# Multi-head cross attention with output projection, residual and layer norm

A Trainium2 kernel in raw Bass, and a series of changes to it. Each change is traced through the code, then its result is given.

The kernel runs 32 steps, one pair of heads each, over 8 batches of 256 rows. Tensor forms the query, score, context and output products from high and low parts; Scalar makes the high parts and exponentials; Vector makes masked scores, reciprocals of the row sums, low parts and the layer norm but for its inverse deviation; Pool makes that, normalises probabilities and makes further low parts. For steps 0 to 29 Vector transposes the probabilities in 32 by 32 squares and Sync carries them through `scratch` into one of two `pT_raw` buffers. Steps 30 and 31 are transposed on Tensor into `gL_bank` and `gU_bank` instead. Every order between engines rests on explicit semaphore counts, such as two `pT_split` increments per step when the low parts of the transposed probabilities are ready.

## The inputs

The reference program's inputs, by name, type and shape:

~~~text
x: float32 [8, 256, 256]
ctx_768: float32 [8, 256, 192]
mask_BxS2_if1: int32 [8, 256]
L0_xattn_Wq: float32 [256, 2048]
L0_xattn_Wk: float32 [192, 2048]
L0_xattn_Wv: float32 [192, 2048]
L0_xattn_Wo: float32 [2048, 256]
L0_xattn_gamma: float32 [256]
L0_xattn_beta: float32 [256]
~~~

## The kernel

This version passes the check below. Parts that the changes do not touch are left out, as marked.

~~~python
from contextlib import ExitStack
import numpy as np
import concourse.bass as bass
from concourse import mybir
F32 = mybir.dt.float32
F32R = mybir.dt.float32r
I32 = mybir.dt.int32
ALU = mybir.AluOpType
ACT = mybir.ActivationFunctionType
P = 128
B = 8
S = 256
KV = 256
H = 8
D = 256
DI = 256
DL = 192
EPS = 1e-5
SCALE = 1.0 / D ** 0.5
UP = DL - P
PAIRS = H // 2
STEPS = B * PAIRS
QT = S // P
KT = KV // P
IT = DI // P
DT = D // P
PW = 2 * P + 2 * UP
MASKED = -3.0e38
WARMING = 4
LAG = 3
OUT_LAG = LAG + 1
SQ = 32
SQUARES = KV // SQ
ROWS = P // SQ
EARLY = 5
def attention_kernel(nc, xT, x, ctxT, ctx, mask, wqT, wkT, wvT, wo, gamma, beta, out, scratch):
    es = ExitStack()
    with es:
        def sb(name, shape, dt=F32):
            return es.enter_context(nc.sbuf_tensor(name, shape, dt))
        def bank(name, shape):
            return es.enter_context(nc.psum_tensor(name, shape, F32))
        def sem(name):
            return es.enter_context(nc.semaphore(name))
# ... lines 45 to 98 left out
        y_last = probs[0][:, 0:QT, :]
        def g_tiles(t):
            if isinstance(t, int) and t < EARLY:
                return tuple(g_early[:, n] for n in range(3))
            return gL_hi[:], gL_lo[:], gU[:]
# ... lines 104 to 111 left out
        def fold_C_banks(j):
            n = (0, 1, 1, 0)[j]
            return fold_banks[2 * n], fold_banks[2 * n + 1]
        pT_banks = [gL_bank, gU_bank]
        def places(name, t):
            if not (isinstance(t, int) and t == STEPS - 2):
                return {"tL": (tL_bank, tL_hi[:], tL_lo[:]),
                        "tU": (tU_bank, tU_hi[:], tU_lo[:])}[name]
            return {"tL": (score_bank[0], xT_hi[:], xT_lo[:]),
                    "tU": (score_bank[1], gU[:, 0, :], gU[:, 1, :])}[name]
        def output(t, q):
            if q == 0 and isinstance(t, int) and t >= STEPS - PAIRS:
                return spare_bank[:].rearrange("p a c -> p (a c)")[:, 0:DI]
            return out_bank[:, q, :]
# ... lines 126 to 180 left out
        def batch_of(src, b):
            if isinstance(b, int):
                return src[b]
            return src[bass.ds(b, 1)].rearrange("o p a c -> p (o a) c")
        @block.sync
        def _(sp):
            def load_xT(b):
                sp.dma_start(xT_raw[:], batch_of(xT, b)).then_inc(xT_in, 16)
            def load_ctxT(b):
                sp.dma_start(ctxT_raw[:], batch_of(ctxT, b)).then_inc(ctxT_in, 16)
            def load_ctx(b):
                sp.dma_start(ctx_raw[:], batch_of(ctx, b)).then_inc(ctx_in, 16)
            def load_x_res(b):
                sp.dma_start(x_res[:], batch_of(x, b)).then_inc(x_res_in, 16)
            def load_mask(b):
                src = mask[b:b + 1] if isinstance(b, int) else mask[bass.ds(b, 1)]
                sp.dma_start(mask_raw[:], src.broadcast_to((P, KV))).then_inc(mask_in, 16)
            def store_out(b):
                sp.wait_ge(y_out_done, QT * b + QT)
                sp.dma_start(batch_of(out, b), y[:]).then_inc(out_stored, 16)
# ... lines 201 to 221 left out
            def load_ahead(b):
                sp.wait_ge(xT_split, b)
                load_xT(b)
                sp.wait_ge(ctxT_split, b)
                load_ctxT(b)
                sp.wait_ge(mask_lowered, b)
                load_mask(b)
            def load_ctx_ahead(b):
                sp.wait_ge(ctx_split, 2 * b)
                load_ctx(b)
            def load_residual(b):
                sp.wait_ge(out_bank_read, b + 1)
                load_x_res(b)
            def carry_squares(t, j, raw_free=True):
                sp.wait_ge(squares_done, 2 * t + 2)
                sp.dma_start(scratch[j].rearrange("i c k jj r -> (i c) (k jj r)"),
                             squares[:].rearrange("p s n r -> p (s n r)")).then_inc(squares_stored, 16)
                sp.wait_ge(squares_stored, 16 * t + 16)
                if raw_free:
                    sp.wait_ge(pT_split, 2 * (t - 2) + 2)
                for jj in range(ROWS):
                    sp.dma_start(pT_raw[j % 2][SQ * jj:SQ * (jj + 1)].rearrange("c k i n r -> c k i (n r)"),
                                 scratch[j][:, :, :, jj, :].rearrange("i c k r -> c k i r")).then_inc(pT_in[j % 2], 16)
            load_ahead(1)
            carry_squares(0, 0, raw_free=False)
            carry_squares(1, 1, raw_free=False)
            carry_squares(2, 2)
            carry_squares(3, 3)
            load_ctx_ahead(1)
            carry_squares(4, 0)
            with sp.Fori(1, B - 1) as b:
                load_ahead(b + 1)
                carry_squares(PAIRS * b + 1, 1)
                carry_squares(PAIRS * b + 2, 2)
                carry_squares(PAIRS * b + 3, 3)
                load_ctx_ahead(b + 1)
                load_residual(b)
                carry_squares(PAIRS * b + 4, 0)
                store_out(b - 1)
            carry_squares(STEPS - 3, 1)
            load_residual(B - 1)
            store_out(B - 2)
            for q in range(QT):
                sp.wait_ge(y_out_done, QT * (B - 1) + 1 + q)
                sp.dma_start(out[B - 1][:, q, :], y_last[:, q, :]).then_inc(out_stored, 16)
            sp.wait_ge(out_stored, 16 * (B + QT))
        @block.tensor
        def _(pe):
            def split_products(into, pairs, first=True, last=True, shared=False):
                for n, (stationary, moving) in enumerate(pairs):
                    ins = nc.tensor.matmul(into, stationary, moving, start=first and n == 0,
                                           stop=last and n == len(pairs) - 1, skip_group_check=shared)
                return ins
            def fold_A(h):
                if h < 2:
                    pe.wait_ge(q_head_in[h], 32)
                elif h % 2 == 0:
                    pe.wait_ge(q_weights_in[h // 2], 32)
                if h >= len(fold_banks):
                    pe.wait_ge(A_split, 2 * (h - len(fold_banks)) + 2)
                dst = fold_banks[h % len(fold_banks)][:].rearrange("p a c -> p (a c)")
                for i in range(IT):
# ... lines 284 to 288 left out
            def fold_C(j):
                pe.wait_ge(o_weights_in[j], 32)
                if j == 0:
                    pe.wait_ge(A_split, 2 * H)
                if j >= 2:
                    pe.wait_ge(C_split, 2 * (PAIRS - 1 - j) + 2)
                lower, upper = fold_C_banks(j)
                for hh in range(2):
# ... lines 297 to 308 left out
            def query_products(t, j, b):
                if j == 0:
                    pe.wait_ge(xT_split, b + 1)
                col = j * PW
                def tile(into, at):
                    pairs = []
                    for i in range(IT):
                        hi, lo = A_hi[:, i, at:at + P], A_lo[:, i, at:at + P]
                        pairs += [(hi, xT_hi[:, i, :]), (hi, xT_lo[:, i, :]), (lo, xT_hi[:, i, :])]
                    return split_products(into, pairs)
                tile(gU_bank[:, 0, :], col + 2 * P).then_inc(g_product, 1)
                tile(gL_bank[:, 0, :], col)
                tile(gL_bank[:, 1, :], col + P).then_inc(g_product, 1)
            def scores(t, j, b, heads=(0, 1)):
                L_hi, L_lo, U = g_tiles(t)
                if j == 0:
                    pe.wait_ge(ctxT_split, b + 1)
                for hh in heads:
                    if hh == 0:
                        pe.wait_ge(g_hi_done, 3 * t + 3)
                        pe.wait_ge(g_split, 3 * t + 2)
                    for q in range(QT):
                        rows = slice(q * P, (q + 1) * P)
                        hi, lo, up = L_hi[:, hh, rows], L_lo[:, hh, rows], U[:, hh, rows]
                        split_products(score_bank[hh][:, q, :],
                                       [(up, ctxT_hi[:, 1, :]), (up, ctxT_lo[:, 1, :]),
                                        (hi, ctxT_hi[:, 0, :]), (hi, ctxT_lo[:, 0, :])], last=False)
                        if hh == 0 and q == 0:
                            pe.wait_ge(g_split, 3 * t + 3)
                        ins = split_products(score_bank[hh][:, q, :], [(lo, ctxT_hi[:, 0, :])], first=False)
                    ins.then_inc(scores_done, 1)
            def transposes(t):
                for hh in range(2):
                    pe.wait_ge(probs_done, 2 * t + 1 + hh)
                    if t == STEPS - 1:
                        pe.wait_ge(pT_split, 2 * t - 1 + hh)
                    for k in range(KT):
                        for q in range(QT):
                            ins = nc.tensor.transpose(pT_banks[hh][:, k, q * P:(q + 1) * P],
                                                      probs[t % 2][:, hh * QT + q, k * P:(k + 1) * P],
                                                      ident[:])
                    ins.then_inc(pT_done, 1)
            def context_products(t, j, b):
                if j == 0:
                    pe.wait_ge(C_split, 2 * (PAIRS - 1))
                    pe.wait_ge(ctx_split, 2 * b + 2)
                hi, lo, tL, tU = pT_hi[j % 2], pT_lo[j % 2], places("tL", t)[0], places("tU", t)[0]
                def halves(into, stationary, moving, first=False, last=False):
                    if isinstance(t, int) and t == 0:
                        return split_products(into[:], [(stationary, moving)], first=first, last=last)
                    for hh in range(2):
                        ins = split_products(into[:, hh, :], [(stationary, moving[:, hh, :])],
                                             first=first and hh == 0, last=last, shared=True)
                    return ins
                pe.wait_ge(pT_hi_done, 2 * t + 2)
                if isinstance(t, int) and t == STEPS - 1:
                    for k in range(KT):
                        halves(tU, ctxU[:, k, :], hi[:, k], first=k == 0)
                    pe.wait_ge(pT_split, 2 * t + 2)
                    for k in range(KT):
                        upper = halves(tU, ctxU[:, k, :], lo[:, k], last=k == KT - 1)
                    upper.then_inc(t_product, 1)
                    for k in range(KT):
                        halves(tL, ctxL_hi[:, k, :], hi[:, k], first=k == 0)
                        halves(tL, ctxL_lo[:, k, :], hi[:, k])
                        lower = halves(tL, ctxL_hi[:, k, :], lo[:, k], last=k == KT - 1)
                    lower.then_inc(t_product, 1)
                    return
                for k in range(KT):
                    halves(tL, ctxL_hi[:, k, :], hi[:, k], first=k == 0)
                    halves(tL, ctxL_lo[:, k, :], hi[:, k])
                if isinstance(t, int) and STEPS - 4 <= t < STEPS - 2:
                    pe.wait_ge(tU_summed, 2 * t)
                for k in range(KT):
                    halves(tU, ctxU[:, k, :], hi[:, k], first=k == 0)
                by_squares = not (isinstance(t, int) and t >= STEPS - 2)
                for k in range(KT):
                    pe.wait_ge(pT_split, 2 * t + (k + 1 if by_squares else 2))
                    end = k == KT - 1
                    lower = halves(tL, ctxL_hi[:, k, :], lo[:, k], last=end)
                    if end:
                        lower.then_inc(t_product, 1)
                    upper = halves(tU, ctxU[:, k, :], lo[:, k], last=end)
                upper.then_inc(t_product, 1)
            def output_lower(t, j, b, q):
                _, L_hi, L_lo = places("tL", t)
                own = isinstance(t, int) and t >= STEPS - PAIRS
                if j == 0 and q == (1 if own else 0):
                    pe.wait_ge(out_bank_read, b + 1)
                if j == 0:
                    pe.wait_ge(C_split, 2 * PAIRS)
                pe.wait_ge(t_split, 2 * t + 1)
                rows = slice(q * P, (q + 1) * P)
                pairs = []
# ... lines 403 to 406 left out
            def output_upper(t, j, q):
                _, U_hi, U_lo = places("tU", t)
                pe.wait_ge(t_split, 2 * t + 2)
                rows = slice(q * P, (q + 1) * P)
                hi, lo = U_hi[:, rows], U_lo[:, rows]
                pairs = [(hi, CU_hi[:, j]), (hi, CU_lo[:, j]), (lo, CU_hi[:, j])]
                return split_products(output(t, q), pairs, first=False, last=j == PAIRS - 1, shared=True)
            def output_lowers(t, j, b):
                for q in range(QT):
                    output_lower(t, j, b, q)
            def output_uppers(t, j):
                for q in range(QT):
                    ins = output_upper(t, j, q)
                ins.then_inc(out_product, 1)
            def output_products(t, j, b):
                output_lowers(t, j, b)
                output_uppers(t, j)
            def step(t, j, b, folds=()):
                jb, bb = (j - LAG) % PAIRS, b - 1 if j < LAG else b
                ja, ba = (j + 1) % PAIRS, b + 1 if j == PAIRS - 1 else b
                scores(t, j, b)
                query_products(t + 1, ja, ba)
                if not (isinstance(t, int) and t < OUT_LAG):
                    output_products(t - OUT_LAG, j, b - 1)
                for pair in folds:
                    fold_C(pair)
                if not (isinstance(t, int) and t < LAG):
                    context_products(t - LAG, jb, bb)
            pe.wait_ge(zeros_made, 1)
            for _ in range(WARMING):
                nc.tensor.matmul(score_bank[0][:, 0, :], zeros[:, 0:P], zeros[:], start=True, stop=True)
            for h in range(H - 2):
                fold_A(h)
            pe.wait_ge(A_split, 4)
            query_products(0, 0, 0)
            for h in range(H - 2, H):
# ... lines 443 to 445 left out
            for t in range(PAIRS, PAIRS + 2):
                step(t, t % PAIRS, t // PAIRS)
            with pe.Fori(1, B - 1) as b:
                step(PAIRS * b + 2, 2, b)
                step(PAIRS * b + 3, 3, b)
                step(PAIRS * b + 4, 0, b + 1)
                step(PAIRS * b + 5, 1, b + 1)
            step(STEPS - 2, 2, B - 1)
            scores(STEPS - 1, 3, B - 1)
            output_lowers(STEPS - 5, 3, B - 2)
            context_products(STEPS - 4, 0, B - 1)
            output_uppers(STEPS - 5, 3)
            pe.wait_ge(constants, 3)
            transposes(STEPS - 2)
            output_lowers(STEPS - 4, 0, B - 1)
            context_products(STEPS - 3, 1, B - 1)
            output_uppers(STEPS - 4, 0)
            transposes(STEPS - 1)
            output_lowers(STEPS - 3, 1, B - 1)
            context_products(STEPS - 2, 2, B - 1)
            output_uppers(STEPS - 3, 1)
            context_products(STEPS - 1, 3, B - 1)
            output_products(STEPS - 2, 2, B - 1)
            for q in range(QT):
                output_lower(STEPS - 1, 3, B - 1, q)
                output_upper(STEPS - 1, 3, q).then_inc(out_product, 1)
        @block.scalar
        def _(act):
            def hi_part(dst, src):
                return nc.scalar.activation(dst, src, ACT.Copy)
            def A_hi_part(h):
                act.wait_ge(A_product, h + 1)
                src = fold_banks[h % len(fold_banks)][:].rearrange("p a c -> p (a c)")[:, 0:IT * DL] \
                    .rearrange("p (i f) -> p i f", i=IT)
                low = (h // 2) * PW + (h % 2) * P
                up = (h // 2) * PW + 2 * P + (h % 2) * UP
                hi_part(A_hi[:, :, low:low + P], src[:, :, 0:P]).then_inc(A_hi_done, 1)
                hi_part(A_hi[:, :, up:up + UP], src[:, :, P:DL]).then_inc(A_hi_done, 1)
            def C_hi_part(j):
                lower, upper = fold_C_banks(j)
                act.wait_ge(C_product, 2 * j + 1)
                hi_part(CL_hi[:, 2 * j:2 * j + 2, :], lower[:]).then_inc(C_hi_done, 1)
                act.wait_ge(C_product, 2 * j + 2)
                hi_part(CU_hi[:, j, :], upper[:, 0, :]).then_inc(C_hi_done, 1)
            def ctxT_hi_part(b):
                act.wait_ge(ctxT_in, 16 * b + 16)
                hi_part(ctxT_hi[:], ctxT_raw[:]).then_inc(ctxT_hi_done, 1)
            def gU_hi_part(t):
                act.wait_ge(g_product, 2 * t + 1)
                U = g_tiles(t)[2]
                hi_part(U[0:UP, 0, :], gU_bank[0:UP, 0, :]).then_inc(g_hi_done, 1)
                hi_part(U[UP:P, 1, :], gU_bank[UP:P, 0, :]).then_inc(g_hi_done, 1)
            def gL_hi_part(t):
                act.wait_ge(g_product, 2 * t + 2)
                hi_part(g_tiles(t)[0], gL_bank[:]).then_inc(g_hi_done, 1)
            def exponentials(t, j, heads=(0, 1)):
                if not (isinstance(t, int) and t < 2):
                    act.wait_ge(squares_done, 2 * (t - 1))
                for n in [QT * hh + q for hh in heads for q in range(QT)]:
                    act.wait_ge(max_done, 4 * t + 1 + n)
                    nc.scalar.activation(probs[j % 2][:, n, :], neg_scores[:, n, :], ACT.Exp,
                                         bias=neg_max[:, n:n + 1], scale=-1.0,
                                         accum_out=row_sum[:, n:n + 1]).then_inc(exp_done, 1)
            def xT_hi_part(b):
                act.wait_ge(xT_in, 16 * b + 16)
                hi_part(xT_hi[:], xT_raw[:]).then_inc(xT_hi_done, 1)
            def pT_hi_part(t, j):
                if isinstance(t, int) and t >= STEPS - 2:
                    for hh in range(2):
                        act.wait_ge(pT_done, 2 * (t - STEPS + 2) + 1 + hh)
                        hi_part(pT_hi[j % 2][:, :, hh, :], pT_banks[hh][:]).then_inc(pT_hi_done, 1)
                    return
                act.wait_ge(pT_in[j % 2], 16 * ROWS // 2 * (t - j % 2) + 16 * ROWS)
                for k in range(KT):
                    hi_part(pT_hi[j % 2][:, k].rearrange("p hh (q i r) -> p (hh q) i r", q=QT, i=ROWS),
                            pT_raw[j % 2][:, k].rearrange("p i n r -> p n i r")).then_inc(pT_hi_done, 1)
            def ctx_hi_part(b):
                act.wait_ge(ctx_in, 16 * b + 16)
                lower, upper = ctx_raw[:, :, 0:P], ctx_raw[:, :, P:DL]
                hi_part(ctxL_hi[:], lower).then_inc(ctx_hi_done, 1)
                hi_part(ctxU[:, :, 0:UP], upper).then_inc(ctx_hi_done, 1)
            def tL_hi_part(t, nth=1):
                act.wait_ge(t_product, 2 * t + nth)
                L_bank, L_hi, _ = places("tL", t)
                hi_part(L_hi, L_bank[:]).then_inc(t_hi_done, 1)
            def tU_move(t, nth=2):
                act.wait_ge(t_product, 2 * t + nth)
                U_bank = places("tU", t)[0]
                nc.scalar.activation(tU_moved[0:UP, :], U_bank[UP:P, 0, :], ACT.Copy).then_inc(tU_share_moved, 1)
                nc.scalar.activation(tU_moved[UP:P, :], U_bank[0:UP, 1, :], ACT.Copy).then_inc(tU_share_moved, 1)
            def t_hi_part(t):
                tL_hi_part(t)
                tU_move(t)
            def tU_hi_part(t):
                act.wait_ge(tU_summed, 2 * t + 2)
                if isinstance(t, int) and STEPS - 4 <= t < STEPS - 2:
                    act.wait_ge(out_product, t)
                hi_part(places("tU", t)[1], tU[:]).then_inc(t_hi_done, 1)
            def step(t, j, b, folds=()):
                before = not (isinstance(t, int) and t < OUT_LAG)
                if before:
                    t_hi_part(t - OUT_LAG)
                if j == PAIRS - 1 and not (isinstance(t, int) and t < PAIRS):
                    ctx_hi_part(b)
                exponentials(t, j, heads=[0])
                if before:
                    tU_hi_part(t - OUT_LAG)
                exponentials(t, j, heads=[1])
                if j == PAIRS - 1:
                    ctxT_hi_part(b + 1)
                gU_hi_part(t + 1)
                gL_hi_part(t + 1)
                if j == 2 and not (isinstance(b, int) and b == B - 1):
                    xT_hi_part(b + 1)
                if isinstance(t, int) and t == 1:
                    ctx_hi_part(b)
                if not (isinstance(t, int) and t < LAG - 1):
                    pT_hi_part(t - LAG + 1, (j - LAG + 1) % PAIRS)
                for pair in folds:
                    C_hi_part(pair)
            for h in range(2):
                tiles = slice(h * DT, (h + 1) * DT)
                act.dma_start(wq_raw[:, tiles], wqT[:, tiles]).then_inc(q_head_in[h], 16)
            A_hi_part(0)
            A_hi_part(1)
# ... lines 571 to 606 left out
        def _(dve):
            def waited():
                dve.sem_inc(waits_passed, 1)
            def lo_part(dst, whole, hi):
                return nc.vector.tensor_tensor(dst, whole, hi.bitcast(F32), ALU.subtract)
            def A_lo_part(h):
                src = fold_banks[h % len(fold_banks)][:].rearrange("p a c -> p (a c)")[:, 0:IT * DL] \
                    .rearrange("p (i f) -> p i f", i=IT)
                low = (h // 2) * PW + (h % 2) * P
                up = (h // 2) * PW + 2 * P + (h % 2) * UP
                dve.wait_ge(A_hi_done, 2 * h + 2)
                lo_part(A_lo[:, :, low:low + P], src[:, :, 0:P], A_hi[:, :, low:low + P]).then_inc(A_split, 1)
                lo_part(A_lo[:, :, up:up + UP], src[:, :, P:DL], A_hi[:, :, up:up + UP]).then_inc(A_split, 1)
            def C_lo_part(j):
                lower, upper = fold_C_banks(j)
                dve.wait_ge(C_hi_done, 2 * j + 1)
                lo_part(CL_lo[:, 2 * j:2 * j + 2, :], lower[:], CL_hi[:, 2 * j:2 * j + 2, :]).then_inc(C_split, 1)
                dve.wait_ge(C_hi_done, 2 * j + 2)
                lo_part(CU_lo[:, j, :], upper[:, 0, :], CU_hi[:, j, :]).then_inc(C_split, 1)
            def lower_mask(b):
                dve.wait_ge(mask_in, 16 * b + 16)
                nc.vector.tensor_scalar(mask_low[:], mask_raw[:], 0, MASKED, ALU.is_equal,
                                        ALU.mult).then_inc(mask_lowered, 1)
            def finish_mask(b):
                dve.wait_ge(mask_lowered, b + 1)
                nc.vector.tensor_scalar(mask_bias[:], mask_low[:], 4.0, None, ALU.mult).then_inc(mask_ready, 1)
            def gU_lo_part(t, hh):
                dve.wait_ge(g_hi_done, 3 * t + 1 + hh)
                own, other = (slice(0, UP), slice(UP, P))[::1 if hh == 0 else -1]
                U = g_tiles(t)[2]
                lo_part(U[other, hh, :], gU_bank[own, 0, :], U[own, hh, :]).then_inc(g_split, 1)
            def gL_lo_part(t):
                dve.wait_ge(g_hi_done, 3 * t + 3)
                L_hi, L_lo, _ = g_tiles(t)
                lo_part(L_lo, gL_bank[:], L_hi).then_inc(g_split, 1)
            def maxima(t, b, heads=(0, 1)):
                for hh in heads:
                    dve.wait_ge(mask_ready, b + 1)
                    dve.wait_ge(scores_done, 2 * t + 1 + hh)
                    waited()
                    for q in range(QT):
                        n = hh * QT + q
                        nc.vector.tensor_tensor_reduce(
                            out=neg_scores[:, n, :], in0=score_bank[hh][:, q, :], in1=mask_bias[:],
                            scale=-SCALE, scalar=3.0e38, op0=ALU.add, op1=ALU.min,
                            accum_out=neg_max[:, n:n + 1]).then_inc(max_done, 1)
            def inverse_sum(t, hh):
                if isinstance(t, int) and t == STEPS - 1:
                    dve.wait_ge(probs_done, 2 * t - 1 + hh)
                dve.wait_ge(exp_done, 4 * t + QT * (hh + 1))
                nc.vector.reciprocal(inv_sum[:, QT * hh:QT * hh + QT],
                                     row_sum[:, QT * hh:QT * hh + QT]).then_inc(inv_done, 1)
            def transpose_squares(t, j, hh):
                if hh == 0 and not (isinstance(t, int) and t == 0):
                    dve.wait_ge(squares_stored, 16 * t)
                dve.wait_ge(probs_done, 2 * t + 1 + hh)
                rows = slice(QT * hh, QT * hh + QT)
                nc.vector.transpose(squares[:, :, rows, :].rearrange("p s n c -> p n s c"),
                                    probs[j % 2][:, rows, :].rearrange("p n (s c) -> p n s c", c=SQ)) \
                    .then_inc(squares_done, 1)
            def pT_lo_part(t):
                if t == STEPS - 2:
                    dve.wait_ge(pT_split, 2 * t)
                for hh in range(2):
                    dve.wait_ge(pT_hi_done, 2 * t + 1 + hh)
                    lo_part(pT_lo[t % 2][:, :, hh, :], pT_banks[hh][:], pT_hi[t % 2][:, :, hh, :]).then_inc(pT_split, 1)
            def t_lo_part_lower(t):
                dve.wait_ge(t_hi_done, 2 * t + 1)
                L_bank, L_hi, L_lo = places("tL", t)
                lo_part(L_lo, L_bank[:], L_hi).then_inc(t_split, 1)
            def tU_sum(t):
                if isinstance(t, int) and t >= STEPS - 4:
                    dve.wait_ge(t_split, 2 * t)
                dve.wait_ge(tU_share_moved, 2 * t + 2)
                for hh, part in enumerate((slice(0, UP), slice(UP, P))):
                    nc.vector.tensor_tensor(tU[part, :], places("tU", t)[0][part, hh, :], tU_moved[part, :],
                                            ALU.add).then_inc(tU_summed, 1)
            def t_lo_part_upper(t):
                dve.wait_ge(t_hi_done, 2 * t + 2)
                _, U_hi, U_lo = places("tU", t)
                lo_part(U_lo, tU[:], U_hi).then_inc(t_split, 1)
            def add_residual(b):
                dve.wait_ge(x_res_in, 16 * b + 16)
                dve.wait_ge(out_product, PAIRS * b + PAIRS)
                dve.wait_ge(out_stored, 16 * b + 16)
                nc.vector.tensor_tensor(y[:], out_bank[:], x_res[:], ALU.add).then_inc(out_bank_read, 1)
            def statistics(b):
                dve.wait_ge(out_bank_read, b + 2)
                for q in range(QT):
                    nc.vector.bn_stats(stats[:, q, :], y[:, q, :]).then_inc(stats_done, 1)
                for q in range(QT):
                    dve.wait_ge(stats_done, QT * b + q + 1)
                    waited()
                    nc.vector.bn_aggr(mean_var[:, q, :], stats[:, q, :]).then_inc(mean_done, 1)
            def centre_tile(rows, q):
                nc.vector.scalar_tensor_tensor(
                    rows[:, q, :], rows[:, q, :], mean_var[:, q, 0:1], gamma_sb[:],
                    ALU.subtract, ALU.mult).then_inc(y_scaled_done, 1)
            def normalise_tile(b, q, rows):
                dve.wait_ge(y_scaled_done, QT * b + q + 1)
                nc.vector.scalar_tensor_tensor(
                    rows[:, q, :], rows[:, q, :], rstd[:, q:q + 1], beta_sb[:],
                    ALU.mult, ALU.add).then_inc(y_out_done, 1)
            def centre(b):
                for q in range(QT):
                    if q == 0:
                        dve.wait_ge(mean_done, QT * b + QT)
                    centre_tile(y, q)
            def normalise(b):
                dve.wait_ge(rstd_done, b + 1)
                for q in range(QT):
                    normalise_tile(b, q, y)
            def step(t, j, b, ends=None, folds=()):
                before = not (isinstance(t, int) and t < OUT_LAG)
                by_squares = not (isinstance(t, int) and t >= STEPS - 2)
                if before:
                    t_lo_part_lower(t - OUT_LAG)
                maxima(t, b, heads=[0])
                if before:
                    tU_sum(t - OUT_LAG)
                inverse_sum(t, 0)
                maxima(t, b, heads=[1])
                if before:
                    t_lo_part_upper(t - OUT_LAG)
                if j == 2 and not (isinstance(b, int) and b == B - 1):
                    lower_mask(b + 1)
                inverse_sum(t, 1)
                if j == 3:
                    finish_mask(b + 1)
                if by_squares:
                    transpose_squares(t, j, 0)
                gU_lo_part(t + 1, 0)
                gU_lo_part(t + 1, 1)
                gL_lo_part(t + 1)
                if by_squares:
                    transpose_squares(t, j, 1)
                if ends is not None and j == 0:
                    centre(ends)
                if ends is not None and j == 1:
                    normalise(ends)
                if ends is not None and j == 3:
                    add_residual(ends)
                    statistics(ends)
                for pair in folds:
                    C_lo_part(pair)
            dve.sem_inc(out_bank_read, 1)
            for h in range(H - 2):
                A_lo_part(h)
            gU_lo_part(0, 0)
            gU_lo_part(0, 1)
            gL_lo_part(0)
            for h in range(H - 2, H):
                A_lo_part(h)
            lower_mask(0)
            finish_mask(0)
            for t in range(PAIRS):
                step(t, t, 0, folds=[t])
            dve.wait_ge(affine_in, 32)
            for t in range(PAIRS, PAIRS + 2):
                step(t, t % PAIRS, t // PAIRS)
            with dve.Fori(1, B - 1) as b:
                step(PAIRS * b + 2, 2, b)
                step(PAIRS * b + 3, 3, b, ends=b - 1)
                step(PAIRS * b + 4, 0, b + 1, ends=b - 1)
                step(PAIRS * b + 5, 1, b + 1, ends=b - 1)
            step(STEPS - 2, 2, B - 1)
            t_lo_part_lower(STEPS - 5)
            maxima(STEPS - 1, B - 1, heads=[0])
            tU_sum(STEPS - 5)
            inverse_sum(STEPS - 1, 0)
            maxima(STEPS - 1, B - 1, heads=[1])
            t_lo_part_upper(STEPS - 5)
            inverse_sum(STEPS - 1, 1)
            t_lo_part_lower(STEPS - 4)
            add_residual(B - 2)
            tU_sum(STEPS - 4)
            t_lo_part_upper(STEPS - 4)
            pT_lo_part(STEPS - 2)
            t_lo_part_lower(STEPS - 3)
            tU_sum(STEPS - 3)
            statistics(B - 2)
            t_lo_part_upper(STEPS - 3)
            pT_lo_part(STEPS - 1)
            centre(B - 2)
            t_lo_part_lower(STEPS - 2)
            tU_sum(STEPS - 2)
            t_lo_part_upper(STEPS - 2)
            tU_sum(STEPS - 1)
            t_lo_part_lower(STEPS - 1)
            t_lo_part_upper(STEPS - 1)
# ... lines 797 to 813 left out
        def _(pool):
            nc.gpsimd.memset(zeros[:], 0.0).then_inc(zeros_made, 1)
            nc.gpsimd.memset(ident[:], 0.0).then_inc(constants, 1)
            nc.gpsimd.memset(eps_col[:], EPS)
            nc.gpsimd.memset(power_col[:], -0.5).then_inc(constants, 1)
            pool.wait_ge(constants, 2)
            nc.gpsimd.affine_select(out=ident[:], in_=ident[:], compare_op=ALU.not_equal, fill=1.0, base=0,
                                    pattern=[[-1, P]], channel_multiplier=1).then_inc(constants, 1)
            def normalise_probs(t, j, heads=(0, 1)):
                for hh in heads:
                    rows = slice(QT * hh, QT * hh + QT)
                    inv = inv_sum[:, rows].rearrange("p (n o) -> p n o", o=1).broadcast_to((P, QT, KV))
                    pool.wait_ge(inv_done, 2 * t + 1 + hh)
                    nc.gpsimd.tensor_tensor(probs[j % 2][:, rows, :], probs[j % 2][:, rows, :], inv, ALU.mult) \
                        .then_inc(probs_done, 1)
            def deviation(b):
                pool.wait_ge(mean_done, QT * b + QT)
                nc.gpsimd.tensor_tensor(var_eps[:], mean_var[:, :, 1], eps_col[:], ALU.add).then_inc(var_eps_done, 1)
                pool.wait_ge(var_eps_done, b + 1)
                nc.gpsimd.tensor_tensor(rstd[:], var_eps[:], power_col[:], ALU.pow).then_inc(rstd_done, 1)
            def lo_part(dst, whole, hi):
                return nc.gpsimd.tensor_tensor(dst, whole, hi.bitcast(F32), ALU.subtract)
            def xT_lo_part(b):
                pool.wait_ge(xT_hi_done, b + 1)
                lo_part(xT_lo[:], xT_raw[:], xT_hi[:]).then_inc(xT_split, 1)
            def pT_lo_part(t, j):
                for k in range(KT):
                    pool.wait_ge(pT_hi_done, 2 * t + 1 + k)
                    nc.gpsimd.tensor_tensor(
                        pT_lo[j % 2][:, k].rearrange("p hh (q i r) -> p (hh q) i r", q=QT, i=ROWS),
                        pT_raw[j % 2][:, k].rearrange("p i n r -> p n i r"),
                        pT_hi[j % 2][:, k].rearrange("p hh (q i r) -> p (hh q) i r", q=QT, i=ROWS).bitcast(F32),
                        ALU.subtract).then_inc(pT_split, 1)
            def ctx_lo_part(b):
                pool.wait_ge(ctx_hi_done, 2 * b + 2)
                lower, upper = ctx_raw[:, :, 0:P], ctx_raw[:, :, P:DL]
                lo_part(ctxL_lo[:], lower, ctxL_hi[:]).then_inc(ctx_split, 1)
                lo_part(ctxU[:, :, UP:2 * UP], upper, ctxU[:, :, 0:UP]).then_inc(ctx_split, 1)
            def ctxT_lo_part(b):
                pool.wait_ge(ctxT_hi_done, b + 1)
                lo_part(ctxT_lo[:], ctxT_raw[:], ctxT_hi[:]).then_inc(ctxT_split, 1)
            def step(t, j, b, ends=None):
                if ends is not None:
                    deviation(ends)
                if j == PAIRS - 1 and not (isinstance(t, int) and t < PAIRS):
                    ctx_lo_part(b)
                normalise_probs(t, j)
                if isinstance(t, int) and t == 1:
                    ctx_lo_part(b)
                if j == PAIRS - 1 and not (isinstance(b, int) and b == B - 1):
                    ctxT_lo_part(b + 1)
                if j == 2 and not (isinstance(b, int) and b == B - 1):
                    xT_lo_part(b + 1)
                if not (isinstance(t, int) and t < LAG - 1):
                    pT_lo_part(t - LAG + 1, (j - LAG + 1) % PAIRS)
            xT_lo_part(0)
            ctxT_lo_part(0)
            for t in range(PAIRS + 2):
                step(t, t % PAIRS, t // PAIRS)
            with pool.Fori(1, B - 1) as b:
                step(PAIRS * b + 2, 2, b)
                step(PAIRS * b + 3, 3, b)
                step(PAIRS * b + 4, 0, b + 1, ends=b - 1)
                step(PAIRS * b + 5, 1, b + 1)
            step(STEPS - 2, 2, B - 1)
            ctx_lo_part(B - 1)
            normalise_probs(STEPS - 1, 3, heads=[0])
            pT_lo_part(STEPS - 3, 1)
            normalise_probs(STEPS - 1, 3, heads=[1])
            deviation(B - 2)
            for q in range(QT):
                col = slice(q, q + 1)
                pool.wait_ge(mean_done, QT * (B - 1) + 1 + q)
                nc.gpsimd.tensor_tensor(var_eps[:, col], mean_var[:, q, 1:2], eps_col[:, col], ALU.add) \
                    .then_inc(var_eps_done, 1)
                pool.wait_ge(var_eps_done, B + q)
                nc.gpsimd.tensor_tensor(rstd[:, col], var_eps[:, col], power_col[:, col], ALU.pow) \
                    .then_inc(rstd_done, 1)
def kernel(x, ctx_768, mask_BxS2_if1, L0_xattn_Wq, L0_xattn_Wk, L0_xattn_Wv, L0_xattn_Wo, L0_xattn_gamma,
           L0_xattn_beta):
    import concourse.bacc as bacc
    from concourse.bass_utils import run_bass_kernel_spmd
    def tiles(a):
        *lead, rows, cols = a.shape
        return np.ascontiguousarray(np.moveaxis(a.reshape(*lead, rows // P, P, cols), -3, -2))
    x, ctx, mask = np.asarray(x), np.asarray(ctx_768), np.asarray(mask_BxS2_if1)
    wq, wk, wv, wo = (np.asarray(w) for w in (L0_xattn_Wq, L0_xattn_Wk, L0_xattn_Wv, L0_xattn_Wo))
# ... lines 901 to 916 left out
    args = [nc.dram_tensor(name, a.shape, mybir.dt.from_np(a.dtype), kind="ExternalInput").ap()
            for name, a in inputs.items()]
    out = nc.dram_tensor("out", (B, P, QT, DI), F32, kind="ExternalOutput").ap()
    scratch = nc.dram_tensor("scratch", (PAIRS, ROWS, SQ, KT, ROWS, 2 * QT * SQ), F32, kind="Internal").ap()
# ... lines 921 to 925 left out
~~~

## The check

Each version is built for the chip and then run in the instruction-level simulator with its race detector on. The run must end, and the outputs must be finite and agree with the reference within bounds. A version can fail by a data race (a PSUM bank conflict among them), a semaphore race, a deadlock, NaN or inf, wrong values, a read of memory that it has not written, or a refusal by the build. The simulator fills memory that was never written with NaN and refuses most reads of bytes that still belong to an earlier tile.

## Change 1, to the kernel above

~~~diff
--- before.py
+++ after.py
@@ -259,6 +259,7 @@
                 carry_squares(PAIRS * b + 4, 0)
                 store_out(b - 1)
             carry_squares(STEPS - 3, 1)
+            carry_squares(STEPS - 2, 2)
             load_residual(B - 1)
             store_out(B - 2)
             for q in range(QT):
@@ -340,8 +341,6 @@
             def transposes(t):
                 for hh in range(2):
                     pe.wait_ge(probs_done, 2 * t + 1 + hh)
-                    if t == STEPS - 1:
-                        pe.wait_ge(pT_split, 2 * t - 1 + hh)
                     for k in range(KT):
                         for q in range(QT):
                             ins = nc.tensor.transpose(pT_banks[hh][:, k, q * P:(q + 1) * P],
@@ -381,7 +380,7 @@
                     pe.wait_ge(tU_summed, 2 * t)
                 for k in range(KT):
                     halves(tU, ctxU[:, k, :], hi[:, k], first=k == 0)
-                by_squares = not (isinstance(t, int) and t >= STEPS - 2)
+                by_squares = not (isinstance(t, int) and t == STEPS - 1)
                 for k in range(KT):
                     pe.wait_ge(pT_split, 2 * t + (k + 1 if by_squares else 2))
                     end = k == KT - 1
@@ -455,11 +454,10 @@
             output_lowers(STEPS - 5, 3, B - 2)
             context_products(STEPS - 4, 0, B - 1)
             output_uppers(STEPS - 5, 3)
-            pe.wait_ge(constants, 3)
-            transposes(STEPS - 2)
             output_lowers(STEPS - 4, 0, B - 1)
             context_products(STEPS - 3, 1, B - 1)
             output_uppers(STEPS - 4, 0)
+            pe.wait_ge(constants, 3)
             transposes(STEPS - 1)
             output_lowers(STEPS - 3, 1, B - 1)
             context_products(STEPS - 2, 2, B - 1)
@@ -510,9 +508,9 @@
                 act.wait_ge(xT_in, 16 * b + 16)
                 hi_part(xT_hi[:], xT_raw[:]).then_inc(xT_hi_done, 1)
             def pT_hi_part(t, j):
-                if isinstance(t, int) and t >= STEPS - 2:
+                if isinstance(t, int) and t == STEPS - 1:
                     for hh in range(2):
-                        act.wait_ge(pT_done, 2 * (t - STEPS + 2) + 1 + hh)
+                        act.wait_ge(pT_done, 1 + hh)
                         hi_part(pT_hi[j % 2][:, :, hh, :], pT_banks[hh][:]).then_inc(pT_hi_done, 1)
                     return
                 act.wait_ge(pT_in[j % 2], 16 * ROWS // 2 * (t - j % 2) + 16 * ROWS)
@@ -665,8 +663,6 @@
                                     probs[j % 2][:, rows, :].rearrange("p n (s c) -> p n s c", c=SQ)) \
                     .then_inc(squares_done, 1)
             def pT_lo_part(t):
-                if t == STEPS - 2:
-                    dve.wait_ge(pT_split, 2 * t)
                 for hh in range(2):
                     dve.wait_ge(pT_hi_done, 2 * t + 1 + hh)
                     lo_part(pT_lo[t % 2][:, :, hh, :], pT_banks[hh][:], pT_hi[t % 2][:, :, hh, :]).then_inc(pT_split, 1)
@@ -718,7 +714,7 @@
                     normalise_tile(b, q, y)
             def step(t, j, b, ends=None, folds=()):
                 before = not (isinstance(t, int) and t < OUT_LAG)
-                by_squares = not (isinstance(t, int) and t >= STEPS - 2)
+                by_squares = not (isinstance(t, int) and t == STEPS - 1)
                 if before:
                     t_lo_part_lower(t - OUT_LAG)
                 maxima(t, b, heads=[0])
@@ -781,7 +777,6 @@
             add_residual(B - 2)
             tU_sum(STEPS - 4)
             t_lo_part_upper(STEPS - 4)
-            pT_lo_part(STEPS - 2)
             t_lo_part_lower(STEPS - 3)
             tU_sum(STEPS - 3)
             statistics(B - 2)
@@ -880,6 +875,7 @@
             normalise_probs(STEPS - 1, 3, heads=[0])
             pT_lo_part(STEPS - 3, 1)
             normalise_probs(STEPS - 1, 3, heads=[1])
+            pT_lo_part(STEPS - 2, 2)
             deviation(B - 2)
             for q in range(QT):
                 col = slice(q, q + 1)
~~~

The change carries step STEPS - 2's probabilities through `squares` and `scratch` instead of `transposes`, moves their low part to Pool, and drops two guarded `pT_split` waits around the tail. Two things are to be checked: whether `carry_squares(STEPS - 2, 2)` refills `pT_raw[0]` only after its last readers, and whether a `pT_split` count awaited in `context_products(STEPS - 2)` implies Pool's own writes of `pT_lo[0]`.

`carry_squares(STEPS - 2, 2)` is step 30 and loads `pT_raw[0]`, last used by step 28. Its loads follow `sp.wait_ge(pT_split, 2 * (t - 2) + 2)`, a count of 58. Pool's increments 57 and 58 are step 28's low parts, each made after Scalar's `pT_hi_done` for that half. Vector's increments need `pT_hi_done` at 63, beyond the 61 and 62 that Scalar raises from this very refill, so they cannot supply the 58. The refill is ordered.

`context_products(STEPS - 2)` now waits for `pT_split` at 61, then 62. Pool reaches 60 over steps 0 to 29 and adds 61 and 62 in `pT_lo_part(STEPS - 2, 2)`. Vector's `pT_lo_part(STEPS - 1)` adds two more after waiting only for `pT_hi_done` at 63 and 64. Those follow `transposes(STEPS - 1)`, which Tensor issues before `context_products(STEPS - 2)`; Pool's subtraction is not in that chain. With Pool still at work, Vector can lift 60 to 61. Tensor's wait then passes on the wrong update and reads step 28's `pT_lo[0]`: a semaphore race on `pT_split`.

Verdict: it fails with a semaphore race.

Result: the version failed with a semaphore race.

~~~text
SemaphoreRace: DVE (I-2625) increments semaphore 146:pT_split from 62 to 63 and is not ordered after PE (I-1425)'s wait for it >= 61, which can be met by Pool (I-2866) (incremented it to 61) and also by this update: on hardware the wait may pass after either.
~~~

## Change 2, to the kernel above

~~~diff
--- before.py
+++ after.py
@@ -259,6 +259,7 @@
                 carry_squares(PAIRS * b + 4, 0)
                 store_out(b - 1)
             carry_squares(STEPS - 3, 1)
+            carry_squares(STEPS - 2, 2)
             load_residual(B - 1)
             store_out(B - 2)
             for q in range(QT):
@@ -340,8 +341,6 @@
             def transposes(t):
                 for hh in range(2):
                     pe.wait_ge(probs_done, 2 * t + 1 + hh)
-                    if t == STEPS - 1:
-                        pe.wait_ge(pT_split, 2 * t - 1 + hh)
                     for k in range(KT):
                         for q in range(QT):
                             ins = nc.tensor.transpose(pT_banks[hh][:, k, q * P:(q + 1) * P],
@@ -381,7 +380,7 @@
                     pe.wait_ge(tU_summed, 2 * t)
                 for k in range(KT):
                     halves(tU, ctxU[:, k, :], hi[:, k], first=k == 0)
-                by_squares = not (isinstance(t, int) and t >= STEPS - 2)
+                by_squares = not (isinstance(t, int) and t == STEPS - 1)
                 for k in range(KT):
                     pe.wait_ge(pT_split, 2 * t + (k + 1 if by_squares else 2))
                     end = k == KT - 1
@@ -510,9 +509,9 @@
                 act.wait_ge(xT_in, 16 * b + 16)
                 hi_part(xT_hi[:], xT_raw[:]).then_inc(xT_hi_done, 1)
             def pT_hi_part(t, j):
-                if isinstance(t, int) and t >= STEPS - 2:
+                if isinstance(t, int) and t == STEPS - 1:
                     for hh in range(2):
-                        act.wait_ge(pT_done, 2 * (t - STEPS + 2) + 1 + hh)
+                        act.wait_ge(pT_done, 1 + hh)
                         hi_part(pT_hi[j % 2][:, :, hh, :], pT_banks[hh][:]).then_inc(pT_hi_done, 1)
                     return
                 act.wait_ge(pT_in[j % 2], 16 * ROWS // 2 * (t - j % 2) + 16 * ROWS)
@@ -665,8 +664,7 @@
                                     probs[j % 2][:, rows, :].rearrange("p n (s c) -> p n s c", c=SQ)) \
                     .then_inc(squares_done, 1)
             def pT_lo_part(t):
-                if t == STEPS - 2:
-                    dve.wait_ge(pT_split, 2 * t)
+                dve.wait_ge(pT_split, 2 * t)
                 for hh in range(2):
                     dve.wait_ge(pT_hi_done, 2 * t + 1 + hh)
                     lo_part(pT_lo[t % 2][:, :, hh, :], pT_banks[hh][:], pT_hi[t % 2][:, :, hh, :]).then_inc(pT_split, 1)
@@ -718,7 +716,7 @@
                     normalise_tile(b, q, y)
             def step(t, j, b, ends=None, folds=()):
                 before = not (isinstance(t, int) and t < OUT_LAG)
-                by_squares = not (isinstance(t, int) and t >= STEPS - 2)
+                by_squares = not (isinstance(t, int) and t == STEPS - 1)
                 if before:
                     t_lo_part_lower(t - OUT_LAG)
                 maxima(t, b, heads=[0])
@@ -781,7 +779,6 @@
             add_residual(B - 2)
             tU_sum(STEPS - 4)
             t_lo_part_upper(STEPS - 4)
-            pT_lo_part(STEPS - 2)
             t_lo_part_lower(STEPS - 3)
             tU_sum(STEPS - 3)
             statistics(B - 2)
@@ -880,6 +877,7 @@
             normalise_probs(STEPS - 1, 3, heads=[0])
             pT_lo_part(STEPS - 3, 1)
             normalise_probs(STEPS - 1, 3, heads=[1])
+            pT_lo_part(STEPS - 2, 2)
             deviation(B - 2)
             for q in range(QT):
                 col = slice(q, q + 1)
~~~

The change sends step STEPS - 2 through `carry_squares` and Pool's `pT_lo_part`, makes Vector's `pT_lo_part` always wait on `pT_split`, and leaves both Tensor `transposes` calls in place. Two things are to be checked: whether `pT_done` at `1 + hh` means that `transposes(STEPS - 1)` has filled `pT_banks[hh]`, and whether every write of `pT_banks` is ordered against their reads by Scalar and Vector.

Each `transposes` call adds one `pT_done` per `hh`. `transposes(STEPS - 2)` comes first on Tensor and makes counts 1 and 2; `transposes(STEPS - 1)` makes 3 and 4. Scalar's `pT_hi_part` takes the bank branch for step 31 alone and waits with `act.wait_ge(pT_done, 1 + hh)`, counts 1 and 2. Step 30's transposes satisfy both, so the wait says nothing about step 31's.

Both calls write the same `pT_banks`: `gL_bank` for `hh` 0 and `gU_bank` for `hh` 1. With `pe.wait_ge(pT_split, 2 * t - 1 + hh)` deleted, `transposes(STEPS - 1)` waits for `probs_done` at 63 and 64, which Pool raises, and for no reader of the banks. Once `pT_done` is 1, Scalar may therefore read `gL_bank` while Tensor overwrites it from `probs[1]`.

The Trainium skill, under "PSUM — Partial Sum Buffer", states that two engines in one bank and quadrant at once collide and that reads return wrong data. Even an early read without overlap takes step 30's probabilities for step 31's. This is a data race on `gL_bank`.

Verdict: it fails with a data race.

Result: the version failed with a data race.

~~~text
PsumBankConflict: PSUM bank conflict (core 0): Activation READ(gL_bank) and the earlier PE WRITE(gL_bank) both use PSUM bank 4, partitions 0-31, and nothing orders them: the earlier instruction is PE instruction #2408 and engine Activation is only synchronized with PE instructions through #2398. Two engines may not access one 2048-byte PSUM bank within the same 32-partition quadrant at the same time, reads included and whether or not their bytes overlap (here partitions 0-127 on PE and 0-127 on Activation): the bank is one single-ported RAM per partition and the hardware does not arbitrate. On trn2 the NEFF runs to completion and NRT reports TRAINIUM_NC_ERROR_TYPE_PSUM_COLLISION (NRT_EXEC_COMPLETED_WITH_ERR, code 1004), a colliding read can return corrupted data and a colliding Activation or DVE write is mostly dropped; measured for every pairing of a PE write, an Activation read or write and a DVE read or write in one block, clean across quadrants and across banks. Order the two with a semaphore wait, or put them on different banks. (neuron-cc's scheduler fences such pairs, in a pass concourse does not run; Tile serializes the accesses to each PSUM bank.)
[cut]
~~~

## Change 3, to the kernel above

~~~diff
--- before.py
+++ after.py
@@ -735,14 +735,14 @@
                     finish_mask(b + 1)
                 if by_squares:
                     transpose_squares(t, j, 0)
+                if ends is not None and j == 0:
+                    centre(ends)
                 gU_lo_part(t + 1, 0)
                 gU_lo_part(t + 1, 1)
                 gL_lo_part(t + 1)
                 if by_squares:
                     transpose_squares(t, j, 1)
                 if ends is not None and j == 0:
-                    centre(ends)
-                if ends is not None and j == 1:
                     normalise(ends)
                 if ends is not None and j == 3:
                     add_residual(ends)
~~~

In the Vector `step`, the change moves `centre(ends)` ahead of `gU_lo_part` and runs `normalise(ends)` at the end of the j == 0 step instead of j == 1. Two things are to be checked: whether Pool's `deviation` can raise `rstd_done` without needing Vector work queued behind `normalise`, and whether `mean_done` orders `centre`'s reads of `mean_var` and rewrites of `y` after `statistics`.

Vector's `normalise(ends)` waits for `rstd_done` at `ends` + 1, one increment per `deviation`. Pool calls `deviation(ends)` at the head of its j == 0 step. It waits for `mean_done` at 2 * `ends` + 2, raised by `statistics(ends)` in Vector's preceding j == 3 step, and for Pool's own `var_eps_done`. Before `normalise`, Vector also passes `transpose_squares(t, j, 1)`, which waits for `probs_done` at 2t + 2; Pool raises that in `normalise_probs`, queued after `deviation`. So Pool is already past both waits, and no Vector work behind `normalise` is needed. The j == 1 call still passes `ends` but matches no branch, so nothing runs twice.

`statistics` issues two `bn_stats` on `y`, and `bn_aggr` for q == 1 waits for `stats_done` at both. `mean_done` at `QT * b + QT` therefore means that both reads of `y` and both writes of `mean_var` are complete. `centre` opens with exactly that wait at its new position. Each `normalise_tile` then waits for its own `y_scaled_done`, so the rewrites of `y` stay in order.

Verdict: it passes the check.

Result: the version passed the check.

## Change 4, to the kernel above

~~~diff
--- before.py
+++ after.py
@@ -259,6 +259,7 @@
                 carry_squares(PAIRS * b + 4, 0)
                 store_out(b - 1)
             carry_squares(STEPS - 3, 1)
+            carry_squares(STEPS - 2, 2)
             load_residual(B - 1)
             store_out(B - 2)
             for q in range(QT):
@@ -340,8 +341,6 @@
             def transposes(t):
                 for hh in range(2):
                     pe.wait_ge(probs_done, 2 * t + 1 + hh)
-                    if t == STEPS - 1:
-                        pe.wait_ge(pT_split, 2 * t - 1 + hh)
                     for k in range(KT):
                         for q in range(QT):
                             ins = nc.tensor.transpose(pT_banks[hh][:, k, q * P:(q + 1) * P],
@@ -381,7 +380,7 @@
                     pe.wait_ge(tU_summed, 2 * t)
                 for k in range(KT):
                     halves(tU, ctxU[:, k, :], hi[:, k], first=k == 0)
-                by_squares = not (isinstance(t, int) and t >= STEPS - 2)
+                by_squares = not (isinstance(t, int) and t == STEPS - 1)
                 for k in range(KT):
                     pe.wait_ge(pT_split, 2 * t + (k + 1 if by_squares else 2))
                     end = k == KT - 1
@@ -455,11 +454,10 @@
             output_lowers(STEPS - 5, 3, B - 2)
             context_products(STEPS - 4, 0, B - 1)
             output_uppers(STEPS - 5, 3)
-            pe.wait_ge(constants, 3)
-            transposes(STEPS - 2)
             output_lowers(STEPS - 4, 0, B - 1)
             context_products(STEPS - 3, 1, B - 1)
             output_uppers(STEPS - 4, 0)
+            pe.wait_ge(constants, 3)
             transposes(STEPS - 1)
             output_lowers(STEPS - 3, 1, B - 1)
             context_products(STEPS - 2, 2, B - 1)
@@ -510,9 +508,9 @@
                 act.wait_ge(xT_in, 16 * b + 16)
                 hi_part(xT_hi[:], xT_raw[:]).then_inc(xT_hi_done, 1)
             def pT_hi_part(t, j):
-                if isinstance(t, int) and t >= STEPS - 2:
+                if isinstance(t, int) and t == STEPS - 1:
                     for hh in range(2):
-                        act.wait_ge(pT_done, 2 * (t - STEPS + 2) + 1 + hh)
+                        act.wait_ge(pT_done, 1 + hh)
                         hi_part(pT_hi[j % 2][:, :, hh, :], pT_banks[hh][:]).then_inc(pT_hi_done, 1)
                     return
                 act.wait_ge(pT_in[j % 2], 16 * ROWS // 2 * (t - j % 2) + 16 * ROWS)
@@ -665,8 +663,7 @@
                                     probs[j % 2][:, rows, :].rearrange("p n (s c) -> p n s c", c=SQ)) \
                     .then_inc(squares_done, 1)
             def pT_lo_part(t):
-                if t == STEPS - 2:
-                    dve.wait_ge(pT_split, 2 * t)
+                dve.wait_ge(pT_split, 2 * t)
                 for hh in range(2):
                     dve.wait_ge(pT_hi_done, 2 * t + 1 + hh)
                     lo_part(pT_lo[t % 2][:, :, hh, :], pT_banks[hh][:], pT_hi[t % 2][:, :, hh, :]).then_inc(pT_split, 1)
@@ -718,7 +715,7 @@
                     normalise_tile(b, q, y)
             def step(t, j, b, ends=None, folds=()):
                 before = not (isinstance(t, int) and t < OUT_LAG)
-                by_squares = not (isinstance(t, int) and t >= STEPS - 2)
+                by_squares = not (isinstance(t, int) and t == STEPS - 1)
                 if before:
                     t_lo_part_lower(t - OUT_LAG)
                 maxima(t, b, heads=[0])
@@ -781,7 +778,6 @@
             add_residual(B - 2)
             tU_sum(STEPS - 4)
             t_lo_part_upper(STEPS - 4)
-            pT_lo_part(STEPS - 2)
             t_lo_part_lower(STEPS - 3)
             tU_sum(STEPS - 3)
             statistics(B - 2)
@@ -880,6 +876,7 @@
             normalise_probs(STEPS - 1, 3, heads=[0])
             pT_lo_part(STEPS - 3, 1)
             normalise_probs(STEPS - 1, 3, heads=[1])
+            pT_lo_part(STEPS - 2, 2)
             deviation(B - 2)
             for q in range(QT):
                 col = slice(q, q + 1)
~~~

The change takes step STEPS - 2 off the Tensor transposes and through `carry_squares` and Pool's `pT_lo_part`, with Vector's `pT_lo_part` always waiting for `pT_split` at `2 * t`. Two things are to be checked: whether that wait keeps Vector's `pT_split` increments behind all of Pool's for STEPS - 2, and whether Pool reaches `pT_lo_part(STEPS - 2, 2)` without depending on Vector work behind that wait.

Pool's `pT_lo_part` adds two to `pT_split` per step and now covers steps 0 to 30, 62 in all. Vector's `pT_lo_part(STEPS - 1)` first passes `dve.wait_ge(pT_split, 2 * t)`, 62, and then makes 63 and 64. Tensor's waits at 61 and 62 in `context_products(STEPS - 2)` can thus be met only by Pool's `k` 0 and `k` 1 writes of `pT_lo[0]`.

Pool's new call follows `normalise_probs` of step 31, which needs `inv_done` at 63 and 64. Vector raises these in `inverse_sum(STEPS - 1, 0)` and `inverse_sum(STEPS - 1, 1)`, ahead of its wait. The call itself needs `pT_hi_done` at 61 and 62, and Scalar's squares branch needs `pT_in[0]` at 32 * 30 + 64 = 1024: sixteen even steps of four loads. The last loads need `squares_done` at 62, from Vector's step 30, and `pT_split` at 58, from Pool. Before the change Vector awaited the same 61 and 62 of `pT_hi_done` still earlier in its queue, so Scalar's way there needs nothing behind the new wait. No circle closes.

The remaining `transposes(STEPS - 1)` follows `scores(STEPS - 1)`, which waited for `g_split` at 96, so earlier readers of both banks are done. It alone makes `pT_done` 1 and 2.

Verdict: it passes the check.

Result: the version passed the check.

## Change 5, on top of change 4

~~~diff
--- before.py
+++ after.py
@@ -732,14 +732,14 @@
                     finish_mask(b + 1)
                 if by_squares:
                     transpose_squares(t, j, 0)
+                if ends is not None and j == 0:
+                    centre(ends)
                 gU_lo_part(t + 1, 0)
                 gU_lo_part(t + 1, 1)
                 gL_lo_part(t + 1)
                 if by_squares:
                     transpose_squares(t, j, 1)
                 if ends is not None and j == 0:
-                    centre(ends)
-                if ends is not None and j == 1:
                     normalise(ends)
                 if ends is not None and j == 3:
                     add_residual(ends)
@@ -765,7 +765,7 @@
                 step(PAIRS * b + 2, 2, b)
                 step(PAIRS * b + 3, 3, b, ends=b - 1)
                 step(PAIRS * b + 4, 0, b + 1, ends=b - 1)
-                step(PAIRS * b + 5, 1, b + 1, ends=b - 1)
+                step(PAIRS * b + 5, 1, b + 1)
             step(STEPS - 2, 2, B - 1)
             t_lo_part_lower(STEPS - 5)
             maxima(STEPS - 1, B - 1, heads=[0])
~~~

The change moves `centre(ends)` before `gU_lo_part` and `normalise(ends)` to the end of the same j == 0 step, and drops `ends` from the loop's j == 1 call. Two things are to be checked: whether each batch in the loop still gets `centre` and `normalise` once before `store_out` and the next `add_residual`, and whether `rstd_done` can reach `b + 1` while Vector waits in `normalise`.

Vector's loop runs b = 1 to 6. Each trip calls `add_residual(b - 1)` and `statistics(b - 1)` in its j == 3 step, then `centre(b - 1)` and `normalise(b - 1)` in the j == 0 step. Batches 0 to 5 get each once; the j == 1 step has no `ends` branch left, so dropping its argument removes nothing. `normalise` brings `y_out_done` to 2b, the count `store_out(b - 1)` awaits at the end of Sync's trip b. The next `add_residual` stands in the following trip, or in the tail after trip 6, and keeps its `out_stored` wait. Batch 6 keeps `centre(B - 2)` in the tail.

Inside `normalise(b)` the wait is `rstd_done` at b + 1, one increment per `deviation`. Pool runs that `deviation` at the head of its j == 0 step, after `mean_done` at 2b + 2, which `statistics(b)` raised one Vector step earlier. Vector reaches `normalise` through `transpose_squares(t, j, 1)`, whose `probs_done` count Pool raises in `normalise_probs`, queued behind `deviation`. Both waits of `deviation` are then past, and `rstd_done` needs nothing more from Vector.

Verdict: it passes the check.

Result: the version passed the check.

## Change 6, on top of change 4

~~~diff
--- before.py
+++ after.py
@@ -341,6 +341,8 @@
             def transposes(t):
                 for hh in range(2):
                     pe.wait_ge(probs_done, 2 * t + 1 + hh)
+                    if t == STEPS - 1:
+                        pe.wait_ge(pT_split, 2 * t - 1 + hh)
                     for k in range(KT):
                         for q in range(QT):
                             ins = nc.tensor.transpose(pT_banks[hh][:, k, q * P:(q + 1) * P],
@@ -353,8 +355,6 @@
                     pe.wait_ge(ctx_split, 2 * b + 2)
                 hi, lo, tL, tU = pT_hi[j % 2], pT_lo[j % 2], places("tL", t)[0], places("tU", t)[0]
                 def halves(into, stationary, moving, first=False, last=False):
-                    if isinstance(t, int) and t == 0:
-                        return split_products(into[:], [(stationary, moving)], first=first, last=last)
                     for hh in range(2):
                         ins = split_products(into[:, hh, :], [(stationary, moving[:, hh, :])],
                                              first=first and hh == 0, last=last, shared=True)
@@ -380,7 +380,7 @@
                     pe.wait_ge(tU_summed, 2 * t)
                 for k in range(KT):
                     halves(tU, ctxU[:, k, :], hi[:, k], first=k == 0)
-                by_squares = not (isinstance(t, int) and t == STEPS - 1)
+                by_squares = not (isinstance(t, int) and t >= STEPS - 2)
                 for k in range(KT):
                     pe.wait_ge(pT_split, 2 * t + (k + 1 if by_squares else 2))
                     end = k == KT - 1
~~~

The change restores the `pT_split` wait in `transposes`, removes the whole-bank t == 0 case from `halves`, and makes `context_products(STEPS - 2)` await the full `pT_split` count. Two things are to be checked: whether at t == 0 the `hh == 1` products, issued without start, overwrite rather than accumulate in `tL_bank` and `tU_bank`, and whether Pool can raise `pT_split` to `2 * t - 1 + hh` while Tensor waits.

`halves` issues `hh` 0 with `first=first and hh == 0`, then `hh` 1 without start. Each half is 256 fp32 columns, so the two fill 2 * 256 * 4 = 2048 bytes, one bank. `ctxL_hi[:, k, :]` and `ctxU[:, k, :]` have 128 columns, so the started matmul writes all four quadrants. The Trainium skill, under "PSUM — Partial Sum Buffer", states that such a matmul clears the written bits of the whole bank there, that matmuls complete in program order, and that one without the flag overwrites where the bit is clear. At k == 0 `hh` 1 finds its columns clear and overwrites, in `tL_bank` and `tU_bank` alike; later products add.

For step 31 the restored wait asks for 61 and 62. Pool reaches them in `pT_lo_part(STEPS - 2, 2)`, after `normalise_probs` of step 31, which rests on `scores(STEPS - 1)`, issued earlier by Tensor. The call needs `pT_hi_done` at 61 and 62, fed by `carry_squares(STEPS - 2, 2)` after `squares_done` 62 and `pT_split` 58. None of these needs `transposes(STEPS - 1)`. `context_products(STEPS - 2)` then finds 62 already reached.

Verdict: it passes the check.

Result: the version passed the check.
